# A change to a kernel

A Trainium2 kernel in raw Bass. Each change is traced through the code before it is run; then its result is given, and at the end why.

## The inputs

From the reference program:

~~~python
kernel_name = 'mk_lm_tower_d1_tok_ids4096_r4_ae824a'
~~~

The reference program's inputs, by name, type and shape:

~~~text
x: int32 [4, 1024]
mask_BS_i1_0: int32 [4, 1024]
mask_BS_i0_1: int32 [4, 1024]
L0_tok_weight: float32 [8000, 1024]
L0_tok_lora_A_cl: float32 [8000, 128]
L0_tok_lora_B_cl: float32 [128, 1024]
L0_tok_lora_A_lm: float32 [8000, 128]
L0_tok_lora_B_lm: float32 [128, 1024]
L0_tok_lora_A_cl_prime: float32 [8000, 128]
L0_tok_lora_B_cl_prime: float32 [128, 1024]
L0_attn_Wq: float32 [1024, 1024]
L0_attn_Wk: float32 [256, 1024]
L0_attn_Wv: float32 [256, 1024]
L0_attn_Wo: float32 [1024, 1024]
L0_ffn_up: float32 [16, 64, 256]
L0_ffn_down: float32 [16, 256, 64]
L0_ffn_perm: int32 [1024]
~~~

## The kernel

This version passes the check below. Parts that the changes do not touch are left out, as marked.

~~~python
import concourse.bass as bass
from concourse import mybir
from contextlib import ExitStack
F32 = mybir.dt.float32
F32R = mybir.dt.float32r
I32 = mybir.dt.int32
ALU = mybir.AluOpType
ACT = mybir.ActivationFunctionType
AX_X = mybir.AxisListType.X
P = 128
B, S, D = 4, 1024, 1024
V, R = 8000, 128
NH, NKV = 32, 8
HD = D // NH
GQ = NH // NKV
T = S // P
KT = D // P
H = S // 2
FH, FD, FM = 16, 64, 256
# ... lines 20 to 23 left out
C_B, C_V, C_M, C_O, C_U, NCHUNK = 0, 4, 6, 16, 24, 28
# ... lines 25 to 42 left out
def plan(first):
# ... lines 44 to 48 left out
    total, k, done, spent = sum(sum(x) for x in work[begin:]), 0, 0, 0
    result = []
    for n in range(NSTEP):
        row = []
        for x in work[n]:
            here = []
            while n >= begin and k < NUSE and done * total <= spent * sum(cost):
                here.append(k)
                done += cost[k]
                k += 1
            row.append(here)
            if n >= begin:
                spent += x
        result.append(row)
# ... lines 63 to 68 stand in the diff
    qh, kt = STEPS[n]
    q0 = max(H * qh, P * kt)
    return q0, H * (qh + 1) - q0
PLAN = {first: plan(first) for first in (False, True)}
START = [[], []] + [list(range(NUSE * n // 10, NUSE * (n + 1) // 10)) for n in range(10)]
def program(nc, ids, mask1, mask0, table_w, table_a1, table_a23, chunks, down, cos, sin, perm_up, perm_down, out):
    with ExitStack() as ctx:
        def sb(name, shape, dt=F32):
            return ctx.enter_context(nc.sbuf_tensor(name, shape, dt))
        def sem(name):
            return ctx.enter_context(nc.semaphore(name))
# ... lines 80 to 85 left out
        x_lo = sb("x_lo", [P, KT, S], F32R)
# ... lines 87 to 96 left out
        rden = sb("rden", [P, H // HD, HD])
        a_own = sb("a_own", [P, 2, 3 * R], F32R)
        rcol = sb("rcol", [P, H // HD, 1])
        ident = sb("ident", [P, P])
# ... lines 101 to 103 left out
        stats = sb("stats", [P, T, 2, 6])
        mv = sb("mv", [P, T, 2])
        ve = sb("ve", [P, T])
        sd = sb("sd", [P, T])
        rstd = sb("rstd", [P, T])
# ... lines 109 to 113 left out
        idx_raw = sb("idx_raw", [P, 3, B * T], I32)
        idx_neg = sb("idx_neg", [P, 3, B * T], I32)
        idx_all = sb("idx_all", [P, 3, B * T + T // 2], I32)
        w_now = sb("w_now", [P, T], I32)
        a_now = sb("a_now", [P, 2, 2, T // 2], I32)
        pu = sb("pu", [P, FH], I32)
        pd = sb("pd", [P, FH // 2], I32)
        ps = ctx.enter_context(nc.psum_tensor("ps", [P, 8, 512], F32))
        r_lo = attn[:].bitcast(F32R)
        attn_flat = attn[:].rearrange("p u n -> p (u n)")
        a_rows = [attn_flat[:, 0:3 * R], attn_flat[:, 3 * R:6 * R], rden[:].rearrange("p c i -> p (c i)")[:, 0:3 * R],
                  vg[:].rearrange("p u t n -> p (u t n)")[:, 0:3 * R]]
# ... lines 126 to 134 stand in the diff
        down_sb = v_all[:].rearrange("p t n -> p (t n)")
        z_sb = x_hi[:].bitcast(F32)
        def hi(s):
            return ring[:, 2 * s, :]
        def lo(s):
            return ring[:, 2 * s + 1, :]
        def slot(c):
            if c < C_V:
                return b_w[:, c, 0, :], b_w[:, c, 1, :], 768
            if c == C_V + 1:
                return kst[:, 0, :], kst[:, 1, :], 1024
            s = {C_V: 3, C_M: 2, C_M + 1: 3}[c]
            return hi(s), lo(s), 1024
        def f32(ap):
            return ap.bitcast(F32)
# ... lines 150 to 157 left out
        w_lo = sem("w_lo")
        idx_cp = sem("idx_cp")
        w_in = [sem(f"w_in{u}") for u in range(4)]
        a_in = [sem(f"a_in{u}") for u in range(4)]
        at_ps = sem("at_ps")
        at_hi = sem("at_hi")
        at_lo = sem("at_lo")
        emb_ps = sem("emb_ps")
        h_set = sem("h_set")
        st_set = sem("st_set")
        mv_set = sem("mv_set")
        ln_ve = sem("ln_ve")
        ln_sd = sem("ln_sd")
        ln_nw = sem("ln_nw")
        y_set = sem("y_set")
# ... lines 173 to 180 left out
        p_swap = sem("p_swap")
        p_add = sem("p_add")
# ... lines 183 to 202 left out
        o_lo = sem("o_lo")
        op_ps = sem("op_ps")
        op_set = sem("op_set")
        y_out = sem("y_out")
        down_in = sem("down_in")
        t_in = [sem(f"t_in{u}") for u in range(4)]
        up_ps = sem("up_ps")
        gel_set = sem("gel_set")
        dn_ps = sem("dn_ps")
        dn_set = sem("dn_set")
        z_out = [sem(f"z_out{u}") for u in range(2)]
# ... lines 214 to 220 stand in the diff
        gate_pe = sem("gate_pe")
        gate_sp = sem("gate_sp")
        block = ctx.enter_context(nc.Block())
        @block.sync
        def _(sp):
# ... lines 226 to 232 stand in the diff
                gate(w_lo, b * NCHUNK + c + 1)
                sp.dma_start(raw[:, u, :], chunks[bass.ds(c, 1), :, :].rearrange("o p n -> (o p) n")).then_inc(raw_in[u], 16)
            def load_group(b, g, u, x):
                cols = slice(H * x, H * x + H)
                for row, half in ((0, 0), (1, 1), (2, 0)):
                    sp.dma_start(f32(ring[HD * row:HD * row + HD, 4 * u:4 * u + GQ, cols]),
                                 qk_dram[half, bass.ds((2 + g) * P, P), cols].rearrange("(j d) n -> d j n", d=HD)).then_inc(qk_in[u][x], 16)
                for row, half in ((0, 0), (1, 0), (2, 1)):
                    sp.dma_start(f32(kst[HD * row:HD * row + HD, u, cols]),
                                 qk_dram[half, bass.ds(g * HD, HD), cols]).then_inc(qk_in[u][x], 16)
            def max_rows(gi, u, x):
                gate(mx_rd, gi * NUSE + USES.index(("T", x)) + 3)
                sp.dma_start(m_dram[0, u, x, :, :], f32(m_hi[:, x, :])).then_inc(m_st, 16)
                sp.dma_start(m_dram[1, u, x, :, :], f32(m_lo[:, x, :])).then_inc(m_st, 16)
# ... lines 247 to 250 left out
            for c in range(C_M):
                load_chunk(0, c, c % 2)
                if c == 1:
                    for dst, src in ((cos_sb[:], cos), (sin_sb[:], sin), (pu[:], perm_up), (pd[:], perm_down)):
                        sp.dma_start(dst, src).then_inc(tables_in, 16)
            with sp.Fori(0, B) as b:
                for c in range(C_M, 10):
                    load_chunk(b, c, c % 2)
                def store(m):
                    for hf in range(2):
                        gate(p_lo, (b * MT + m) * 2 + hf + 3)
                        for x, src in ((0, r_hi), (1, r_lo)):
                            sp.dma_start(qk_dram[x, bass.ds(m * P, P), H * hf:H * hf + H], f32(src[:, hf, :])).then_inc(p_out[hf], 16)
# ... lines 264 to 299 left out
                sp.dma_start(down_sb, down).then_inc(down_in, 16)
                with sp.Fori(0, 4) as n:
                    for u in range(2):
                        load_chunk(b, n * 2 + u + 20, u)
                with sp.Fori(0, T) as t:
                    gate(y_lo, (b * 2 + 1) * T + t + 3)
                    for x, src in enumerate((x_hi, x_lo)):
                        sp.dma_start(y_dram[D * x:D * x + D, bass.ds(t * P, P)].rearrange("(k p) n -> p k n", p=P),
                                     f32(src[:, :, bass.ds(t * P, P)])).then_inc(y_out, 16)
                for c in range(C_M):
                    load_chunk(b + 1, c, c % 2)
                gate(y_out, (b + 1) * (32 * T))
                for u in range(2):
                    gate(z_out[u], (b + 1) * (16 * FH // 4))
# ... lines 314 to 324 stand in the diff
            pool.sem_inc(p_lo, 2)
            pool.sem_inc(o_lo, 2)
            pool.memset(ident[:], 0.0).then_inc(consts, 1)
            scratch = attn[:, 0, 0:P]
            pool.memset(scratch, 0.0).then_inc(consts, 1)
            pool.memset(ones[:], 1.0).then_inc(consts, 1)
            pool.wait_ge(consts, 3)
            pool.affine_select(out=ident[:], in_=ident[:], compare_op=ALU.not_equal, fill=1.0, base=0,
# ... lines 333 to 336 left out
            pool.tensor_copy(ident_r[:], ident[:]).then_inc(consts, 1)
# ... lines 338 to 340 left out
            def gate(s, value):
                pool.wait_ge(s, value)
                pool.sem_inc(gate_pool, 1)
            def split_lo(b, c, s, u):
                gate(w_hi, b * NCHUNK + c + 1)
                pool.tensor_tensor(lo(s), raw[:, u, :], f32(hi(s)), ALU.subtract).then_inc(w_lo, 1)
            def first_lo(b, c):
                dst_hi, dst_lo, n = slot(c)
                gate(w_hi, b * NCHUNK + c + 1)
                pool.tensor_tensor(dst_lo, raw[:, c % 2, 0:n], f32(dst_hi), ALU.subtract).then_inc(w_lo, 1)
            def lora_rows(t):
                u = t % 4
                for dst, table, k in ((a_rows[u][:, 0:R], table_a1, 0), (a_rows[u][:, R:3 * R], table_a23, 1)):
                    pool.indirect_dma_start(dst, None, table, bass.IndirectOffsetOnAxis(ap=a_now[:, t // 4, k, u:u + 1], axis=0)).then_inc(a_in[u], 16)
            pool.tensor_copy(a_now[:, 0, :, :], idx_all[:, 1:3, 0:T // 2]).then_inc(idx_cp, 1)
            pool.wait_ge(idx_cp, 1)
            for t in range(4):
                lora_rows(t)
            for c in range(C_M):
                first_lo(0, c)
            with pool.Fori(0, B) as b:
# ... lines 362 to 369 stand in the diff
                    if t < 4:
                        gate(at_ps, b * T + t + 1)
                        lora_rows(t + 4)
                for c in (C_M, C_M + 1):
                    first_lo(b, c)
                gate(v_ps, (b + 1) * T)
                gate(w_lo, b * NCHUNK + 8 + 2)
                pool.memset(f32(kst[96:98, :, :]), 1.0).then_inc(k_ones, 1)
                gate(k_ones, b + 1)
                def rotated_lo(m, hf):
                    gate(p_hi, (b * MT + m) * 2 + hf + 1)
                    pool.tensor_tensor(r_lo[:, hf, :], r_cos[:, hf, :], f32(r_hi[:, hf, :]), ALU.subtract).then_inc(p_lo, 1)
                with pool.Fori(0, MT // 2 - 1) as mm:
# ... lines 383 to 389 left out
                def values(g, u):
                    pool.tensor_copy(vg[:, u, :, :], v_all[:, :, bass.ds(g * HD, HD)]).then_inc(vg_set, 1)
# ... lines 392 to 409 left out
                def split_attn(g, qh):
# ... lines 411 to 414 left out
                    pool.tensor_tensor(col, attn[:, qh, :], f32(src), ALU.subtract).then_inc(o_lo, 1)
# ... lines 416 to 425 left out
                with pool.Fori(0, 2) as nn:
# ... lines 427 to 430 left out
                pool.tensor_copy(a_now[:, 0, :, :], idx_all[:, 1:3, bass.ds((b + 1) * T, T // 2)]).then_inc(idx_cp, 1)
                gate(idx_cp, b * 3 + 4)
                def gather(hh):
                    pool.indirect_dma_start(f32(x_lo[:, hh % 4, :]), None, y_dram, bass.IndirectOffsetOnAxis(ap=pu[:, hh:hh + 1], axis=0)).then_inc(t_in[hh % 4], 16)
                for hh in range(4):
                    gather(hh)
# ... lines 437 to 449 stand in the diff
                    first_lo(b + 1, c)
            for u in range(4):
                pool.wait_ge(a_in[u], (2 * B + 1) * 32)
        @block.scalar
        def _(act):
            act.sem_inc(v_set, 4)
            act.sem_inc(e_set, 1)
            act.sem_inc(gel_set, 2)
            def gate(s, value):
                act.wait_ge(s, value)
                act.sem_inc(gate_act, 1)
            def split_hi(b, pair, s, u):
                gate(raw_in[u], (b * (NCHUNK // 2) + pair + 1) * 16)
                act.activation(hi(s), raw[:, u, :], ACT.Copy).then_inc(w_hi, 1)
            def first_hi(b, c):
                dst_hi, _, n = slot(c)
                gate(raw_in[c % 2], (b * (NCHUNK // 2) + c // 2 + 1) * 16)
                act.activation(dst_hi, raw[:, c % 2, 0:n], ACT.Copy).then_inc(w_hi, 1)
            def root(ln, t):
                gate(ln_ve, ln * T + t + 1)
                act.activation(sd[:, t:t + 1], ve[:, t:t + 1], ACT.Sqrt).then_inc(ln_sd, 1)
# ... lines 471 to 489 stand in the diff
                act.wait_ge(emb_ps, (b + 1) * T)
                first_hi(b, C_M)
                for t in range(T):
                    act.wait_ge(v_ps, b * T + t + 1)
                    act.activation(v_all[:, t, :], ps[:, V_BANKS[t % 4], 0:NKV * HD], ACT.Copy).then_inc(v_set, 1)
                    if t in V_TURNS:
                        stream_hi(ln, V_TURNS[t], 6)
                first_hi(b, C_M + 1)
                def rotated_hi(m, hf):
                    gate(p_add, (b * MT + m) * 2 + hf + 1)
                    act.wait_ge(p_out[hf], (b * MT + m + 1) * 32)
                    act.activation(r_hi[:, hf, :], r_cos[:, hf, :], ACT.Copy).then_inc(p_hi, 1)
                with act.Fori(0, MT // 2 - 1) as mm:
# ... lines 503 to 507 left out
                for u in range(2):
                    rotated_hi(MT - 2 + u, 0)
                    rotated_hi(MT - 2 + u, 1)
                def group(g, first=False, last=False):
# ... lines 512 to 518 stand in the diff
                        if n == 2 and not first:
                            attn_hi(g - 1, 1)
                        if n == 6:
                            attn_hi(g, 0)
                        if last and n in (4, 5):
                            split_hi(b, C_O // 2, n - 4, n - 4)
                def attn_hi(g, qh):
                    gate(o_nm, (b * NKV + g) * 2 + qh + 2)
                    act.activation(x_hi[:, bass.ds(g, 1), H * qh:H * qh + H].rearrange("p o n -> p (o n)"),
                                   attn[:, qh, :], ACT.Copy).then_inc(o_hi, 1)
                group(0, first=True)
                with act.Fori(0, 3) as gg:
# ... lines 531 to 534 left out
                gate(st_ps, (b + 1) * (NKV * NSTEP))
# ... lines 536 to 542 left out
                ln = b * 2 + 1
                for t in range(T + 2):
                    if t < T:
                        root(ln, t)
                    else:
# ... lines 548 to 565 stand in the diff
            dve.sem_inc(h_set, 2)
            dve.sem_inc(y_lo, 2)
            dve.sem_inc(p_out[0], 32)
            dve.sem_inc(p_out[1], 32)
# ... lines 570 to 576 stand in the diff
                dve.sem_inc(gate_dve, 1)
            chain = [0]
            def link(ins):
                chain[0] += 1
# ... lines 581 to 584 left out
            link(v.tensor_tensor(idx_raw[:, 1, :], idx_raw[:, 1, :], idx_raw[:, 0, :], ALU.mult))
            link(v.tensor_tensor(idx_raw[:, 2, :], idx_raw[:, 2, :], idx_raw[:, 0, :], ALU.mult))
            link(v.tensor_scalar(idx_neg[:], idx_raw[:], 0, V, ALU.is_lt, ALU.mult))
            link(v.tensor_tensor(idx_raw[:], idx_raw[:], idx_neg[:], ALU.add))
            link(v.memset(idx_all[:, :, B * T:B * T + T // 2], 0))
# ... lines 590 to 642 stand in the diff
                    fill = list(between)
                    def one():
                        if fill:
                            maximum(0, 0, fill.pop(0))
                    r = (b * MT + m) * 2 + hf
                    gate(p_lo, r + 1)
                    gate(p_ps, r + 1)
                    bank = ps[:, 2 * u + hf, :]
                    v.tensor_tensor(r_sin[:, hf, :], bank, sin_sb[:, H * hf:H * hf + H], ALU.mult).then_inc(p_sin, 1)
# ... lines 652 to 662 stand in the diff
                    gi = b * NKV + g
                    bank = ps[:, 6 + k % 2, :]
                    if USES[k][0] == "P":
                        _, qt, kh, w, j, heads = USES[k]
# ... lines 667 to 675 left out
                    else:
# ... lines 677 to 680 left out
                        v.tensor_tensor(m_lo[:, x, :], bank[0:MROWS, 0:P], f32(m_hi[:, x, :]), ALU.subtract).then_inc(mx_rd, 1)
                def normalise_attn(g, qh, between=()):
                    fill = list(between)
                    def one():
# ... lines 685 to 689 left out
                    v.transpose(rden[:].rearrange("p c i -> p (c i)"), ps[:, 5, :]).then_inc(o_rd, 1)
                    one()
                    gate(o_rd, k * 3 + 1)
                    v.reciprocal(rcol[:], rden[:, :, 0:1]).then_inc(o_rd, 1)
                    one()
                    gate(o_rd, k * 3 + 2)
                    v.transpose(rden[:], rcol[:].to_broadcast([P, H // HD, HD])).then_inc(o_rd, 1)
                    one()
                    gate(o_rd, k * 3 + 3)
                    v.tensor_tensor(attn[:, qh, :], ps[:, 4, :], rden[:].rearrange("p c i -> p (c i)"), ALU.mult).then_inc(o_nm, 1)
# ... lines 700 to 717 left out
                group(0, 0, first=True)
                with dve.Fori(0, 3) as gg:
                    group(gg * 2 + 1, 1)
                    group(gg * 2 + 2, 0)
                group(7, 1, last=True)
                normalise_attn(7, 1)
                def add_output(n, t, bank):
                    cols = h[:, t, bass.ds(n * 256, 256)]
                    gate(op_ps, (b * 4 + n) * T + t + 1)
                    v.tensor_tensor(cols, ps[:, bank, 0:256], cols, ALU.add).then_inc(op_set, 1)
# ... lines 728 to 753 stand in the diff
            def gate(s, value):
                pe.wait_ge(s, value)
                pe.sem_inc(gate_pe, 1)
            pe.wait_ge(consts, 7)
            def halves(lhs_hi, lhs_lo, rhs_hi, rhs_lo):
                return ((lhs_hi, rhs_hi), (lhs_lo, rhs_hi), (lhs_hi, rhs_lo))
            def turn_stream(ln, t, pair, ahead):
                n = ln * T + t
                pe.wait_ge(y_set, n + 1)
                pe.wait_ge(y_lo, n + 3 - ahead)
# ... lines 764 to 798 stand in the diff
                        pe.wait_ge(h_set, (b + 1) * T + 2)
                    pe.wait_ge(y_lo, b * 2 * T + t + 3)
                    pe.wait_ge(v_set, b * T + t + 1)
                    wv = ((hi(3), lo(3)), (kst[:, 0, :], kst[:, 1, :]))
                    terms = [(l, r) for k in range(KT) for l, r in halves(
                        x_hi[:, k, P * t:P * t + P], x_lo[:, k, P * t:P * t + P],
                        *(w[:, 256 * (k % 4):256 * (k % 4) + 256] for w in wv[k // 4]))]
                    for k, (l, r) in enumerate(terms):
                        last = mm_(ps[:, V_BANKS[t % 4], 0:256], l, r, start=k == 0, stop=k == len(terms) - 1)
                    last.then_inc(v_ps, 1)
                    if t in V_TURNS:
                        turn_stream(b * 2, V_TURNS[t], 6, 1)
                gate(v_set, b * T + 6 + 4)
                def projection(m, u, hf, uses=()):
                    r = (b * MT + m) * 2 + hf
                    pe.wait_ge(p_lo, r + 1)
                    terms = [(l, rr) for k in range(KT) for l, rr in halves(
                        hi(2 + u)[:, P * k:P * k + P], lo(2 + u)[:, P * k:P * k + P],
                        x_hi[:, k, H * hf:H * hf + H], x_lo[:, k, H * hf:H * hf + H])]
                    for k, (l, rr) in enumerate(terms):
                        last = mm_(ps[:, 2 * u + hf, :], l, rr, start=k == 0, stop=k == len(terms) - 1)
                        if k % 6 == 2 and k // 6 < len(uses):
                            maximum(0, 0, uses[k // 6], 0)
                    last.then_inc(p_ps, 1)
                def maximum(g, u, k, half):
                    gi = b * NKV + g
                    bank = ps[:, 6 + k % 2, :]
                    if USES[k][0] == "P":
                        _, qt, kh, w, j0, heads = USES[k]
                        n = before(k)
                        if n == 0:
                            pe.wait_ge(qk_in[u][0], (b * (NKV // 2) + half + 1) * 96)
                        if n == FIRST:
                            pe.wait_ge(qk_in[u][1], (b * (NKV // 2) + half + 1) * 96)
                        pe.wait_ge(mx_rd, gi * NUSE + k + 1)
                        for j in range(heads):
                            last = mm_(bank[:, w * j:w * j + w], ring[0:96, 4 * u + j0 + j, P * qt:P * qt + P], kst[0:96, u, H * kh:H * kh + w],
                                       start=True, stop=True)
                        if kh == qt // 4:
                            for j in range(heads):
                                last = mm_(bank[:, w * j + w - P:w * j + w], ident_r[:], causal[:], start=False, stop=True, skip_group_check=True)
                        last.then_inc(mx_ps, 1)
                    else:
# ... lines 842 to 844 left out
                        nc.tensor.transpose(bank[0:MROWS, 0:P], negm[:, u, x, :], ident[:]).then_inc(m_ps, 1)
                with pe.Fori(0, 2) as mm:
                    for u in range(2):
                        pe.wait_ge(w_lo, b * NCHUNK + C_M + mm * 2 + u + 1 + 2)
# ... lines 849 to 852 left out
                for n in range(12):
                    m, u, hf = 4 + n // 2, n // 2 % 2, n % 2
                    if hf == 0:
                        pe.wait_ge(w_lo, b * NCHUNK + C_M + m + 1 + 2)
# ... lines 857 to 859 left out
                def scores(g, u, n, own, half):
# ... lines 861 to 865 left out
                    if half == 0 and n == 4:
                        pe.wait_ge(qk_in[u][1], (b * (NKV // 2) + own + 1) * 96)
                    if half == 0:
                        pe.wait_ge(e_set, gi * NSTEP + n + 1)
                    for j in (2 * half, 2 * half + 1):
                        last = mm_(ps[:, j, 0:w], kst[0:98, u, P * kt:P * kt + P], ring[0:98, 4 * u + j, q0:q0 + w], start=True, stop=True)
                    if half == 1:
                        last.then_inc(st_ps, 1)
                def weighted(g, u, n, sums):
# ... lines 875 to 887 left out
                    for j in range(GQ):
                        last = mm_(ps[HD * j:HD * j + HD, bank, c0:c0 + w], lhs, work[:, n % 3, j, 0:w],
                                   start=kt == 0, stop=kt == 4 * qh + 3, skip_group_check=True)
                    if sums and kt == 4 * qh + 3:
                        last.then_inc(o_ps, 1)
                def group(g, u, own, half, first=False, last=False):
                    for n in range(NSTEP):
# ... lines 895 to 899 left out
                        for pair in range(2):
                            maxima()
                            scores(g, u, n, own, pair)
                        for m in WEIGHTED[n]:
                            for sums in (False, True):
# ... lines 905 to 907 left out
                                elif not first:
                                    weighted(g - 1, 1 - u, NSTEP + m, sums)
                        maxima()
                group(0, 0, 0, 0, first=True)
                with pe.Fori(0, 3) as gg:
                    group(gg * 2 + 1, 1, gg, gg + 1)
                    group(gg * 2 + 2, 0, gg + 1, gg + 1)
                group(7, 1, 3, 4, last=True)
# ... lines 916 to 922 stand in the diff
                        x_hi[:, k, P * t:P * t + P], x_lo[:, k, P * t:P * t + P],
                        hi(2 * nu + k // 4)[:, 256 * (k % 4):256 * (k % 4) + 256],
                        lo(2 * nu + k // 4)[:, 256 * (k % 4):256 * (k % 4) + 256])]
                    for k, (l, r) in enumerate(terms):
                        last = mm_(ps[:, bank, 0:256], l, r, start=k == 0, stop=k == len(terms) - 1)
                    last.then_inc(op_ps, 1)
# ... lines 929 to 934 stand in the diff
                    output(3, 1, t, t % 4, t + 1 if t < 4 else t + 5)
                    if t >= 2:
                        turn_stream(b * 2 + 1, t - 2, 4 + 2 * (t % 2), 2)
                for t in (T - 2, T - 1):
                    turn_stream(b * 2 + 1, t, 4 + 2 * (t % 2), 2)
# ... lines 940 to 971 stand in the diff
    return w.reshape(k, P, n, rows).transpose(2, 1, 0, 3).reshape(n, P, k * rows)
def kernel(**inputs):
    import numpy as np
    import concourse.bacc as bacc
    from concourse.bass_utils import run_bass_kernel_spmd as run
    a = {k: np.asarray(v) for k, v in inputs.items()}
    def columns(x):
        return np.ascontiguousarray(x.reshape(B * T, P).T)
# ... lines 980 to 989 left out
    up = a["L0_ffn_up"].reshape(4, 4, FD, FM).transpose(0, 2, 1, 3).reshape(4, FD, 4 * FM)
    up = np.concatenate([up, up], 1)
    chunks = np.concatenate([b_chunks, wv, wk, wq, wo, up], 0)
    down = a["L0_ffn_down"].reshape(FH, 2, P, FD).transpose(2, 0, 1, 3).reshape(P, FH * 2 * FD)
    inv = (np.float32(1.0) / np.float32(10000.0) ** (np.arange(0, HD, 2, dtype=np.float32) / np.float32(HD))).astype(np.float32)
# ... lines 995 to 1008 left out
    for name, arr in arrays.items():
        arr = np.ascontiguousarray(arr)
        feeds[f"{name}_dram"] = arr
        aps.append(nc.dram_tensor(f"{name}_dram", arr.shape, mybir.dt.from_np(arr.dtype), kind="ExternalInput").ap())
# ... lines 1013 to 1016 left out
~~~

## The check

Each version is built for the chip and then run in the instruction-level simulator with its race detector on. The run must end, and the outputs must be finite and agree with the reference within bounds. A version can fail by a data race, a semaphore race, a deadlock, NaN or inf, wrong values, a read of memory that it has not written, or a refusal by the build. The simulator fills memory that was never written with NaN and refuses most reads of bytes that still belong to an earlier tile.

## Change 1, to the kernel above

~~~diff
--- before.py
+++ after.py
@@ -63,6 +63,7 @@
     result[-1][-1] += range(k, NUSE)
     return result
 IDLE = 1500
+F_PAIRS = [6, 0]
 V_BANKS = [0, 1, 4, 5]
 V_TURNS = {0: T - 2, 3: T - 1}
 def step_range(n):
@@ -126,9 +127,9 @@
         a_t = [a_own[:], r_hi[:].rearrange("p u n -> p (u n)")[:, 0:6 * R].rearrange("p (x n) -> p x n", x=2)]
         flat = work[:].rearrange("p a j n -> p (a j n)")
         y = flat[:, 2048:4096].rearrange("p (u n) -> p u n", u=2)
-        r_cos = flat[:, 3072:4096].rearrange("p (u n) -> p u n", u=2)
-        r_sin = flat[:, 4096:5120].rearrange("p (u n) -> p u n", u=2)
-        r_swap = flat[:, 5120:6144].rearrange("p (u n) -> p u n", u=2)
+        r_cos = flat[:, 4096:5120].rearrange("p (u n) -> p u n", u=2)
+        r_sin = flat[:, 5120:6144].rearrange("p (u n) -> p u n", u=2)
+        r_swap = rden[:].rearrange("p c i -> p (c i)")
         gel = flat[:, 0:4096].rearrange("p (a m n) -> p a m n", a=4, m=2)
         d_out = flat[:, 4096:6144].rearrange("p (u n) -> p u n", u=2)
         b_w = ring[:, 0:6, :].rearrange("p a n -> p (a n)").rearrange("p (c x n) -> p c x n", c=4, x=2)
@@ -214,7 +215,7 @@
         z_in = [sem(f"z_in{x}") for x in range(4)]
         f_ps = sem("f_ps")
         f_set = sem("f_set")
-        stored = sem("stored")
+        stored = [sem(f"stored{x}") for x in range(4)]
         gate_pool = sem("gate_pool")
         gate_act = sem("gate_act")
         gate_dve = sem("gate_dve")
@@ -226,7 +227,8 @@
             def gate(s, value):
                 sp.wait_ge(s, value)
                 sp.sem_inc(gate_sp, 1)
-            sp.sem_inc(stored, 16 * T)
+            for x in range(4):
+                sp.sem_inc(stored[x], 32)
             for dst, src in ((idx_raw[:, 0, :], ids), (idx_raw[:, 1, :], mask1), (idx_raw[:, 2, :], mask0)):
                 sp.dma_start(dst, src).then_inc(loaded, 16)
             def load_chunk(b, c, u):
@@ -314,11 +316,11 @@
                 for x in range(4):
                     cols = slice(2 * P * x, 2 * P * x + 2 * P)
                     sp.dma_start(z_sb[:, :, cols], z_dram[:, cols].rearrange("(k p) n -> p k n", p=P)).then_inc(z_in[x], 16)
-                with sp.Fori(0, T) as t:
+                for t in range(T):
                     gate(f_set, b * T + t + 3)
-                    sp.dma_start(out[bass.ds((b * T + t) * P, P), :],
-                                 h[:, bass.ds(t, 1), :].rearrange("p o n -> p (o n)")).then_inc(stored, 16)
-            sp.wait_ge(stored, 16 * (B + 1) * T)
+                    sp.dma_start(out[bass.ds((b * T + t) * P, P), :], h[:, t, :]).then_inc(stored[t // 2], 16)
+            for x in range(4):
+                sp.wait_ge(stored[x], 32 * (B + 1))
         @block.gpsimd
         def _(pool):
             pool.sem_inc(w_lo, 2)
@@ -362,8 +364,9 @@
                 pool.tensor_copy(w_now[:], idx_all[:, 0, bass.ds(b * T, T)]).then_inc(idx_cp, 1)
                 pool.tensor_copy(a_now[:, 1, :, :], idx_all[:, 1:3, bass.ds(b * T + T // 2, T // 2)]).then_inc(idx_cp, 1)
                 gate(idx_cp, b * 3 + 3)
-                gate(stored, (b + 1) * (16 * T))
                 for t in range(T):
+                    if t % 2 == 0:
+                        gate(stored[t // 2], (b + 1) * 32)
                     if t >= 4:
                         gate(h_set, b * T + t - 4 + 3)
                     pool.indirect_dma_start(h[:, t, :], None, table_w, bass.IndirectOffsetOnAxis(ap=w_now[:, t:t + 1], axis=0)).then_inc(w_in[t % 4], 16)
@@ -437,13 +440,13 @@
                 for pp in range(FH // 2):
                     for hh in (2 * pp, 2 * pp + 1):
                         if hh + 4 < FH:
-                            gate(up_ps, b * (2 * FH) + hh * 2 + 2)
+                            gate(up_ps, (b * (FH // 2) + pp) * 4 + 3 + hh % 2)
                             gather(hh + 4)
                     if 2 <= pp < 6:
                         lora_rows(pp - 2)
                     for c in {3: (0,), 5: (1,), 6: (2,), 7: (3,)}.get(pp, ()):
                         first_lo(b + 1, c)
-                    gate(dn_set, b * (FH // 2) + pp + 3)
+                    gate(dn_set, (b * (FH // 2) + pp + 1) * 2 + 4)
                     pool.indirect_dma_start(z_dram, bass.IndirectOffsetOnAxis(ap=pd[:, pp:pp + 1], axis=0),
                                             d_out[:, pp % 2, :], None).then_inc(z_out[pp % 2], 16)
                 for c in range(C_V, C_M):
@@ -471,19 +474,21 @@
             def stream_hi(ln, t, pair):
                 gate(y_ps, ln * T + t + 1)
                 act.activation(x_hi[:, :, P * t:P * t + P], ps[:, pair:pair + 2, :].rearrange("p a (k n) -> p (a k) n", n=P), ACT.Copy).then_inc(y_hi, 1)
-            for c in range(C_M):
+            def lora_hi(b, t):
+                gate(at_ps, b * T + t + 1)
+                act.activation(a_t[t % 2][:, 0, :], ps[:, t % 2, 0:3 * R], ACT.Copy).then_inc(at_hi, 1)
+            for c in range(C_V):
+                first_hi(0, c)
+            for t in range(2):
+                lora_hi(0, t)
+            for c in range(C_V, C_M):
                 first_hi(0, c)
             with act.Fori(0, B) as b:
-                def lora_hi(t):
-                    act.wait_ge(at_ps, b * T + t + 1)
-                    act.activation(a_t[t % 2][:, 0, :], ps[:, t % 2, 0:3 * R], ACT.Copy).then_inc(at_hi, 1)
                 ln = b * 2
-                lora_hi(0)
-                for t in range(T):
-                    if t < T - 1:
-                        lora_hi(t + 1)
-                    if t >= 1:
-                        root(ln, t - 1)
+                for t in range(1, T):
+                    if 1 < t + 1 < T:
+                        lora_hi(b, t + 1)
+                    root(ln, t - 1)
                     if t >= 2:
                         stream_hi(ln, t - 2, 6)
                 root(ln, T - 1)
@@ -512,7 +517,7 @@
                     gi = b * NKV + g
                     for n in range(NSTEP):
                         w = step_range(n)[1]
-                        if first and n == 1:
+                        if first and n == 2:
                             gate(p_lo, (b + 1) * (2 * MT) + 2)
                         act.wait_ge(st_ps, gi * NSTEP + n + 1)
                         act.activation(work[:, n % 3, :, 0:w], ps[:, 0:GQ, 0:w], ACT.Exp, scale=SCALE).then_inc(e_set, 1)
@@ -548,18 +553,22 @@
                         next_hi(26 + t - T)
                     if t >= 2:
                         stream_hi(ln, t - 2, 4 + 2 * (t % 2))
-                for hh in range(FH):
-                    for c, done in {5: ((0, 3),), 9: ((1, 7),), 12: ((2, 11),), 13: ((3, 11),)}.get(hh, ()):
-                        gate(up_ps, b * (2 * FH) + 2 * done + 2)
+                for pp in range(FH // 2):
+                    for c, done in {3: ((0, 2),), 5: ((1, 4),), 6: ((2, 6),), 7: ((3, 6),)}.get(pp, ()):
+                        gate(up_ps, (b * (FH // 2) + done) * 4)
                         first_hi(b + 1, c)
                     for hf in range(2):
-                        act.wait_ge(up_ps, b * (2 * FH) + 2 * hh + hf + 1)
-                        if hh >= 2 and hf == 0:
-                            act.wait_ge(dn_ps, b * (FH // 2) + hh // 2)
-                        act.activation(gel[:, 2 * (hh % 2) + hf, :, :], ps[:, 2 * hf:2 * hf + 2, :], ACT.Gelu).then_inc(gel_set, 1)
+                        for e in range(2):
+                            n = (b * (FH // 2) + pp) * 4 + 2 * hf + e
+                            act.wait_ge(up_ps, n + 1)
+                            if pp and e == 0:
+                                act.wait_ge(dn_ps, (b * (FH // 2) + pp - 1) * 2 + hf + 1)
+                            act.activation(gel[:, 2 * hf + e, :, :], ps[:, 2 * e:2 * e + 2, :], ACT.Gelu).then_inc(gel_set, 1)
                 gate(up_ps, (b + 1) * (2 * FH))
                 first_hi(b + 1, C_V)
                 first_hi(b + 1, C_V + 1)
+                for t in range(2):
+                    lora_hi(b + 1, t)
         @block.vector
         def _(dve):
             v = nc.vector
@@ -570,7 +579,7 @@
             dve.sem_inc(mx_rd, 2)
             dve.sem_inc(o_nm, 1)
             dve.sem_inc(op_set, 8)
-            dve.sem_inc(dn_set, 2)
+            dve.sem_inc(dn_set, 4)
             dve.sem_inc(f_set, 2)
             def gate(s, value):
                 dve.wait_ge(s, value)
@@ -590,53 +599,71 @@
             v.tensor_scalar(idx_all[:, :, 0:B * T], idx_raw[:], 0, V - 1, ALU.max, ALU.min).then_inc(idx_ok, 1)
             dve.wait_ge(tables_in, 4 * 16)
             v.tensor_scalar(pu[FD:P, :], pu[FD:P, :], D, None, ALU.add).then_inc(pu_set, 1)
-            def tile_stats(ln, t):
-                n = ln * T + t
-                for k in range(2):
-                    v.bn_stats(out=stats[:, t, k, :], in_=h[:, t, H * k:H * k + H]).then_inc(st_set, 1)
-                gate(st_set, n * 2 + 2)
+            def tile_stats(ln, t, k):
+                v.bn_stats(out=stats[:, t, k, :], in_=h[:, t, H * k:H * k + H]).then_inc(st_set, 1)
+            def tile_mean(ln, t):
+                gate(st_set, (ln * T + t) * 2 + 2)
                 v.bn_aggr(out=mv[:, t, :], in_=stats[:, t, :, :].rearrange("p k s -> p (k s)")).then_inc(mv_set, 1)
-                gate(mv_set, n + 1)
+            def tile_var(ln, t):
+                gate(mv_set, ln * T + t + 1)
                 v.tensor_scalar(ve[:, t:t + 1], mv[:, t, 1:2], EPS, None, ALU.add).then_inc(ln_ve, 1)
-            def normalise(ln, t):
+            def newton(ln, t, step):
                 n = ln * T + t
                 one, inv, nw = ve[:, t:t + 1], rstd[:, t:t + 1], nwt[:, t:t + 1]
-                gate(ln_sd, n + 1)
-                v.reciprocal(inv, sd[:, t:t + 1]).then_inc(ln_nw, 1)
-                gate(ln_nw, n * 4 + 1)
-                v.scalar_tensor_tensor(nw, inv, inv, one, ALU.mult, ALU.mult).then_inc(ln_nw, 1)
-                gate(ln_nw, n * 4 + 2)
-                v.tensor_scalar(nw, nw, -0.5, 1.5, ALU.mult, ALU.add).then_inc(ln_nw, 1)
-                gate(ln_nw, n * 4 + 3)
-                v.tensor_tensor(inv, inv, nw, ALU.mult).then_inc(ln_nw, 1)
-                gate(ln_nw, n * 4 + 4)
-                v.tensor_scalar(y[:, t % 2, :], h[:, t, :], mv[:, t, 0:1], inv, ALU.subtract, ALU.mult).then_inc(y_set, 1)
+                if step == 0:
+                    gate(ln_sd, n + 1)
+                    v.reciprocal(inv, sd[:, t:t + 1]).then_inc(ln_nw, 1)
+                    return
+                gate(ln_nw, n * 4 + step)
+                if step == 1:
+                    v.scalar_tensor_tensor(nw, inv, inv, one, ALU.mult, ALU.mult).then_inc(ln_nw, 1)
+                if step == 2:
+                    v.tensor_scalar(nw, nw, -0.5, 1.5, ALU.mult, ALU.add).then_inc(ln_nw, 1)
+                if step == 3:
+                    v.tensor_tensor(inv, inv, nw, ALU.mult).then_inc(ln_nw, 1)
+            def normalise(ln, t):
+                gate(ln_nw, (ln * T + t) * 4 + 4)
+                v.tensor_scalar(y[:, t % 2, :], h[:, t, :], mv[:, t, 0:1], rstd[:, t:t + 1], ALU.subtract, ALU.mult).then_inc(y_set, 1)
+            def layernorm_step(ln, t, extra=None):
+                small = [lambda k=k: newton(ln, t - 1, k) for k in range(4)] if t >= 1 else [lambda: None] * 4
+                big = []
+                if t < T:
+                    big = [lambda: tile_stats(ln, t, 0), lambda: tile_stats(ln, t, 1)]
+                if extra:
+                    big.append(extra)
+                for k in range(4):
+                    small[k]()
+                    if big:
+                        big.pop(0)()
+                if t < T:
+                    tile_mean(ln, t)
+                if t >= 1:
+                    normalise(ln, t - 1)
+                if t < T:
+                    tile_var(ln, t)
             def stream_lo(ln, t, pair):
                 gate(y_hi, ln * T + t + 1)
                 cols = slice(P * t, P * t + P)
                 v.tensor_tensor(x_lo[:, :, cols], ps[:, pair:pair + 2, :].rearrange("p a (k n) -> p (a k) n", n=P),
                                 f32(x_hi[:, :, cols]), ALU.subtract).then_inc(y_lo, 1)
+            def lora_lo(b, t):
+                gate(at_hi, b * T + t + 1)
+                v.tensor_tensor(a_t[t % 2][:, 1, :], ps[:, t % 2, 0:3 * R], f32(a_t[t % 2][:, 0, :]), ALU.subtract).then_inc(at_lo, 1)
+            for t in range(2):
+                lora_lo(0, t)
             with dve.Fori(0, B) as b:
-                def lora_lo(t):
-                    u = t % 2
-                    gate(at_hi, b * T + t + 1)
-                    v.tensor_tensor(a_t[u][:, 1, :], ps[:, u, 0:3 * R], f32(a_t[u][:, 0, :]), ALU.subtract).then_inc(at_lo, 1)
-                lora_lo(0)
-                lora_lo(1)
-                for t in range(T):
+                for t in range(T + 1):
                     n = b * T + t
-                    gate(w_in[t % 4], (b * 2 + t // 4 + 1) * 16)
-                    gate(emb_ps, n + 1)
-                    pair = 2 + 2 * (t % 2)
-                    v.scalar_tensor_tensor(h[:, t, :], ps[:, pair:pair + 2, :].rearrange("p a n -> p (a n)"), 2.0, h[:, t, :],
-                                           ALU.mult, ALU.add).then_inc(h_set, 1)
-                    gate(h_set, n + 3)
-                    tile_stats(b * 2, t)
-                    if t + 2 < T:
-                        lora_lo(t + 2)
-                    if t >= 2:
-                        stream_lo(b * 2, t - 2, 6)
-                    normalise(b * 2, t)
+                    if t >= 3:
+                        stream_lo(b * 2, t - 3, 6)
+                    if t < T:
+                        gate(w_in[t % 4], (b * 2 + t // 4 + 1) * 16)
+                        gate(emb_ps, n + 1)
+                        two = 2 + 2 * (t % 2)
+                        v.scalar_tensor_tensor(h[:, t, :], ps[:, two:two + 2, :].rearrange("p a n -> p (a n)"), 2.0, h[:, t, :],
+                                               ALU.mult, ALU.add).then_inc(h_set, 1)
+                        gate(h_set, n + 3)
+                    layernorm_step(b * 2, t, (lambda: lora_lo(b, t + 2)) if t + 2 < T else None)
                 for t in (T - 2, T - 1):
                     stream_lo(b * 2, t, 6)
                 def rotate(m, u, hf, between=()):
@@ -652,11 +679,11 @@
                     v.tensor_tensor(r_cos[:, hf, :], bank, cos_sb[:, H * hf:H * hf + H], ALU.mult).then_inc(p_cos, 1)
                     one()
                     gate(p_sin, r + 1)
-                    v.stream_shuffle(r_swap[:, hf, :], r_sin[:, hf, :], [i ^ 1 for i in range(32)]).then_inc(p_swap, 1)
+                    v.stream_shuffle(r_swap, r_sin[:, hf, :], [i ^ 1 for i in range(32)]).then_inc(p_swap, 1)
                     one()
                     gate(p_cos, r + 1)
                     gate(p_swap, r + 1)
-                    v.tensor_tensor(r_cos[:, hf, :], r_cos[:, hf, :], r_swap[:, hf, :], ALU.add).then_inc(p_add, 1)
+                    v.tensor_tensor(r_cos[:, hf, :], r_cos[:, hf, :], r_swap, ALU.add).then_inc(p_add, 1)
                     while fill:
                         one()
                 def maximum(g, u, k):
@@ -728,26 +755,29 @@
                 with dve.Fori(0, 3) as n:
                     for t in range(T):
                         add_output(n, t, t)
-                for t in range(T):
-                    add_output(3, t, t % 4)
-                    gate(op_set, (b * 4 + 3) * T + t + 1 + 8)
-                    tile_stats(b * 2 + 1, t)
-                    if t >= 2:
-                        stream_lo(b * 2 + 1, t - 2, 4 + 2 * (t % 2))
-                    normalise(b * 2 + 1, t)
+                for t in range(T + 1):
+                    if t >= 3:
+                        stream_lo(b * 2 + 1, t - 3, 4 + 2 * ((t - 3) % 2))
+                    if t < T:
+                        add_output(3, t, t % 4)
+                        gate(op_set, (b * 4 + 3) * T + t + 1 + 8)
+                    layernorm_step(b * 2 + 1, t)
                 for t in (T - 2, T - 1):
                     stream_lo(b * 2 + 1, t, 4 + 2 * (t % 2))
                 for pp in range(FH // 2):
                     u = pp % 2
                     if pp >= 2:
                         gate(z_out[u], (b * (FH // 4) + pp // 2) * 16)
-                    gate(dn_ps, b * (FH // 2) + pp + 1)
-                    v.tensor_copy(d_out[:, u, :], ps[:, 4 + 2 * u:6 + 2 * u, :].rearrange("p a n -> p (a n)")).then_inc(dn_set, 1)
+                    for hf in range(2):
+                        gate(dn_ps, (b * (FH // 2) + pp) * 2 + hf + 1)
+                        v.tensor_copy(d_out[:, u, H * hf:H * hf + H], ps[:, 4 + 2 * u + hf, :]).then_inc(dn_set, 1)
+                for t in range(2):
+                    lora_lo(b + 1, t)
                 with dve.Fori(0, T // 2) as tt:
                     for u in range(2):
                         row = h[:, bass.ds(tt * 2 + u, 1), :].rearrange("p o n -> p (o n)")
                         gate(f_ps, b * T + tt * 2 + u + 1)
-                        v.tensor_tensor(row, ps[:, 2 * u:2 * u + 2, :].rearrange("p a n -> p (a n)"), row, ALU.add).then_inc(f_set, 1)
+                        v.tensor_tensor(row, ps[:, F_PAIRS[u]:F_PAIRS[u] + 2, :].rearrange("p a n -> p (a n)"), row, ALU.add).then_inc(f_set, 1)
         @block.tensor
         def _(pe):
             mm_ = nc.tensor.matmul
@@ -764,35 +794,39 @@
                 for k in range(KT):
                     last = nc.tensor.transpose(ps[:, pair + k // 4, P * (k % 4):P * (k % 4) + P], y[:, t % 2, P * k:P * k + P], ident[:])
                 last.then_inc(y_ps, 1)
+            def turn_rows(b, t):
+                pe.wait_ge(a_in[t % 4], (b * 2 + t // 4 + 1) * 32)
+                for k in range(3):
+                    last = nc.tensor.transpose(ps[:, t % 2, R * k:R * k + R], a_rows[t % 4][:, R * k:R * k + R], ident[:])
+                last.then_inc(at_ps, 1)
+            def embed(b, t):
+                u = t % 2
+                n = b * T + t
+                pe.wait_ge(at_lo, n + 1)
+                pe.wait_ge(h_set, n + 1)
+                for c in range(4):
+                    dst = ps[:, 2 + 2 * u + c // 2, 256 * (c % 2):256 * (c % 2) + 256]
+                    terms = [(l, r) for k in range(3) for l, r in halves(
+                        a_t[u][:, 0, R * k:R * k + R], a_t[u][:, 1, R * k:R * k + R],
+                        b_w[:, c, 0, 256 * k:256 * k + 256], b_w[:, c, 1, 256 * k:256 * k + 256])]
+                    for k, (l, r) in enumerate(terms):
+                        last = mm_(dst, l, r, start=k == 0, stop=k == len(terms) - 1)
+                last.then_inc(emb_ps, 1)
+            def first_tiles(b):
+                turn_rows(b, 0)
+                turn_rows(b, 1)
+                pe.wait_ge(w_lo, b * NCHUNK + C_V + 2)
+                embed(b, 0)
+                embed(b, 1)
+            first_tiles(0)
             with pe.Fori(0, B) as b:
-                def turn_rows(t):
-                    pe.wait_ge(a_in[t % 4], (b * 2 + t // 4 + 1) * 32)
-                    for k in range(3):
-                        last = nc.tensor.transpose(ps[:, t % 2, R * k:R * k + R], a_rows[t % 4][:, R * k:R * k + R], ident[:])
-                    last.then_inc(at_ps, 1)
-                def embed(t):
-                    u = t % 2
-                    n = b * T + t
-                    pe.wait_ge(at_lo, n + 1)
-                    pe.wait_ge(h_set, n + 1)
-                    for c in range(4):
-                        dst = ps[:, 2 + 2 * u + c // 2, 256 * (c % 2):256 * (c % 2) + 256]
-                        terms = [(l, r) for k in range(3) for l, r in halves(
-                            a_t[u][:, 0, R * k:R * k + R], a_t[u][:, 1, R * k:R * k + R],
-                            b_w[:, c, 0, 256 * k:256 * k + 256], b_w[:, c, 1, 256 * k:256 * k + 256])]
-                        for k, (l, r) in enumerate(terms):
-                            last = mm_(dst, l, r, start=k == 0, stop=k == len(terms) - 1)
-                    last.then_inc(emb_ps, 1)
-                pe.wait_ge(f_set, b * T + 1)
-                turn_rows(0)
                 pe.wait_ge(f_set, b * T + 2)
-                pe.wait_ge(w_lo, b * NCHUNK + C_V + 2)
-                for t in range(T):
+                turn_rows(b, 2)
+                for t in range(2, T):
                     if t < T - 1:
-                        turn_rows(t + 1)
-                    embed(t)
-                    if t >= 2:
-                        turn_stream(b * 2, t - 2, 6, 1)
+                        turn_rows(b, t + 1)
+                    embed(b, t)
+                    turn_stream(b * 2, t - 2, 6, 1)
                 pe.wait_ge(w_lo, b * NCHUNK + C_M + 2)
                 for t in range(T):
                     if t == 2:
@@ -916,7 +950,7 @@
                 for n in (NSTEP - 2, NSTEP - 1):
                     weighted(7, 1, n, False)
                     weighted(7, 1, n, True)
-                gate(o_lo, (b + 1) * (2 * NKV) + 2)
+                gate(o_lo, (b + 1) * (2 * NKV) + 1)
                 def output(n, nu, t, bank, read):
                     pe.wait_ge(op_set, (b * 4 + n) * T + read)
                     terms = [(l, r) for k in range(KT) for l, r in halves(
@@ -929,6 +963,8 @@
                 for n in range(3):
                     pe.wait_ge(w_lo, b * NCHUNK + C_O + n * 2 + 2 + 2)
                     for t in range(T):
+                        if n == 0 and t == 4:
+                            pe.wait_ge(o_lo, (b + 1) * (2 * NKV) + 2)
                         output(n, n % 2, t, t, t + 1)
                 pe.wait_ge(w_lo, b * NCHUNK + C_O + 6 + 2 + 2)
                 for t in range(T):
@@ -940,32 +976,45 @@
                 pe.wait_ge(y_lo, (b * 2 + 2) * T + 2)
                 pe.wait_ge(down_in, (b + 1) * 16)
                 pe.wait_ge(w_lo, b * NCHUNK + NCHUNK + 2)
-                for pp in range(FH // 2):
+                def up(pp, hf):
                     for e in range(2):
                         hh = 2 * pp + e
-                        pe.wait_ge(t_in[hh % 4], (b * (FH // 4) + hh // 4 + 1) * 16)
-                        for hf in range(2):
-                            pe.wait_ge(gel_set, b * (2 * FH) + 2 * hh + hf + 1)
-                            for m in range(2):
-                                w0 = FM * (hh % 4) + P * m
-                                for k, w in enumerate((hi(hh // 4), lo(hh // 4))):
-                                    last = mm_(ps[:, 2 * hf + m, :], w[:, w0:w0 + P], x_lo[:, hh % 4, H * hf:H * hf + H], start=k == 0, stop=k == 1)
-                            last.then_inc(up_ps, 1)
-                    pe.wait_ge(dn_set, b * (FH // 2) + pp + 1)
-                    pe.wait_ge(gel_set, b * (2 * FH) + 4 * pp + 4 + 2)
-                    for hf in range(2):
+                        if hf == 0:
+                            pe.wait_ge(t_in[hh % 4], (b * (FH // 4) + hh // 4 + 1) * 16)
+                        pe.wait_ge(gel_set, (b * (FH // 2) + pp) * 4 + 2 * hf + e + 1)
                         for m in range(2):
-                            for e in range(2):
-                                w0 = ((2 * pp + e) * 2 + m) * FD
-                                last = mm_(ps[FD * e:FD * e + FD, 4 + 2 * (pp % 2) + hf, :], down_sb[:, w0:w0 + FD],
-                                           gel[:, 2 * e + hf, m, :], start=m == 0, stop=m == 1, skip_group_check=True)
+                            w0 = FM * (hh % 4) + P * m
+                            for k, w in enumerate((hi(hh // 4), lo(hh // 4))):
+                                last = mm_(ps[:, 2 * e + m, :], w[:, w0:w0 + P], x_lo[:, hh % 4, H * hf:H * hf + H], start=k == 0, stop=k == 1)
+                        last.then_inc(up_ps, 1)
+                def downward(pp, hf):
+                    n = (b * (FH // 2) + pp) * 2 + hf
+                    pe.wait_ge(dn_set, n + 1)
+                    pe.wait_ge(gel_set, (b * (FH // 2) + pp) * 4 + 2 * hf + 4)
+                    for m in range(2):
+                        for e in range(2):
+                            w0 = ((2 * pp + e) * 2 + m) * FD
+                            last = mm_(ps[FD * e:FD * e + FD, 4 + 2 * (pp % 2) + hf, :], down_sb[:, w0:w0 + FD],
+                                       gel[:, 2 * hf + e, m, :], start=m == 0, stop=m == 1, skip_group_check=True)
                     last.then_inc(dn_ps, 1)
+                for pp in range(FH // 2):
+                    up(pp, 0)
+                    if pp:
+                        downward(pp - 1, 1)
+                    up(pp, 1)
+                    downward(pp, 0)
+                downward(FH // 2 - 1, 1)
+                pe.wait_ge(gel_set, (b + 1) * (2 * FH) + 2)
+                pe.wait_ge(dn_set, (b + 1) * FH + 2)
+                first_tiles(b + 1)
+                pe.wait_ge(at_lo, (b + 1) * T + 2)
+                pe.wait_ge(dn_set, (b + 1) * FH + 4)
                 for t in range(T):
                     if t % 2 == 0:
                         pe.wait_ge(z_in[t // 2], (b + 1) * 16)
                     pe.wait_ge(f_set, b * T + t + 1)
                     for k in range(KT):
-                        last = nc.tensor.transpose(ps[:, 2 * (t % 2) + k // 4, P * (k % 4):P * (k % 4) + P], z_sb[:, k, P * t:P * t + P], ident[:])
+                        last = nc.tensor.transpose(ps[:, F_PAIRS[t % 2] + k // 4, P * (k % 4):P * (k % 4) + P], z_sb[:, k, P * t:P * t + P], ident[:])
                     last.then_inc(f_ps, 1)
 def _tiles(w, rows):
     k, n = w.shape[0] // P, w.shape[1] // rows
~~~

### Trace

1. Hunks in order.
- `F_PAIRS = [6, 0]`: PSUM pairs of the final transposes.
- `r_cos` moves to flat 4096:5120 and `r_sin` to 5120:6144; `r_swap` becomes all of `rden`, one [P,512] for both halves.
- `stored` splits into four semaphores; the SP output loop is unrolled and the pool gates per row pair.
- Pool FFN gates on `up_ps` and `dn_set` are renumbered.
- ACT: `lora_hi` for tiles 0 and 1 moves before the loop and to the end of the body; the group gate moves from n==1 to n==2; the gelu order is by pair, half, head.
- DVE: `dn_set` seed 4, layernorm split into interleaved steps, `stream_lo` one step later, `lora_lo` moved, half-width `d_out` copies.
- PE: `first_tiles` hoisted, `o_lo` wait split, up/downward interleaved, F banks changed.

2. Overlay. `work` is three slots of 2048 columns. Slot 1 is `y` (2048:4096); slot 2 now holds `r_cos` and `r_sin`. Does exp destroy `r_cos`? Exp n=2 is the first write of slot 2, and `if first and n == 2: gate(p_lo, (b + 1) * (2 * MT) + 2)` needs every `rotated_lo` (seed 2). Exp n=1 covers only `y`, whose transposes precede the scores on PE. `d_out` shares slot 2: SP gates `z_out` before loading `z_in`, PE waits `z_in`, DVE waits `f_ps`, so the scatters have landed before the next rotate.

3. `r_swap` on `rden`: 16*32 = 512 columns, matching `bank`. Shuffle r+1 overwrites what add r reads; both are DVE, whose queue is strict FIFO, and `gate(p_sin, r + 1)` in the next rotate waits on a DVE multiply issued after that add. The read after write is held by `gate(p_swap, r + 1)`. `rden` is also `a_rows[2]`: row set 6 is read by `turn_rows(b, 6)` before `embed(6)`, and DVE has passed `emb_ps` for tile 7 before rotating. Row set 2 of b+1 is gathered at pp=4, after `normalise_attn(7,1)`. No overlap remains.

4. `stored[x]`: seed 32, two DMAs of 16 per batch. The pool at batch b waits (b+1)*32: at b=0 only the seed, at b=1 64, both stores. The end waits 32*(B+1). Full sums only, so an intermediate count of two DMAs in flight is never used.

5. FFN counts. `up` order per pair is (hf0,e0),(hf0,e1),(hf1,e0),(hf1,e1). `up` waits 4pp+2hf+e+1 against seed 2, so the gelu two back is finished: the same bank pair 2e. At pp=1, hf0, e0 it needs three gelus, the third being (pp0,hf1,e0), the last reader of banks 0,1. `downward` waits 4pp+2hf+4, meaning 4pp+2hf+2 gelus: both heads of that half. `dn_set` n+1 with seed 4 means copies through n-4, and the bank 4+2*(pp%2)+hf repeats every four. `gel[:, 2*hf+e]` is rewritten after `dn_ps` (pp-1)*2+hf+1, the same half of the previous pair.

6. Pool gather: 4pp+3+hh%2 is exactly the second-half read of head hh. The scatter gate (pp+1)*2+4 is both halves of pp copied. `b_w` chunks: c=0 covers ring rows 0,1 (heads 0..3, two pairs), c=1 rows 1,2 (four pairs), c=2 and c=3 rows 3..5 (six pairs): `done` 2,4,6,6 agree.

7. Could FFN deadlock? Pool at pp waits for downward(pp,1), issued on PE after up(pp+1,0), which needs heads 2pp+2 and 2pp+3, gathered at pool pp-1. ACT at pp=6 needs up through pair 5 and raw chunk 2, which needs w_lo of chunk 0 (pool pp=3). ACT at pp=7 needs chunk 1 (pool pp=5). Pool pp=5 needs downward(5,1), reached at PE pp=6 with ACT's pair 5 done. At pp=7 `up(7,0)` needs 27 and 28 gelus, all pairs through 6. The chain advances.

8. `first_tiles(b+1)`. `gel_set` (b+1)*32+2 means all gelus: banks 0..3 free. `dn_set` (b+1)*16+2 means all copies but pp=7's two: banks 4,5 free for `embed(b+1,1)`. F uses 6,7 and 0,1 after `at_lo` +2 and `dn_set` +4. The four `w_lo` chunks come at pool pp≤7. `lora_hi(b+1)` follows `first_hi` of C_V and C_V+1, whose raw loads need chunks 2 and 3 lo: no dependence on F. On the last trip the extra rows are the `a_in` total (2B+1)*32, and `h_set` B*T+2 is already there. `a_t[1]` lies in `r_hi`, whose store feeds loads used long before; the lines gating those loads are left out.

9. Next batch: `f_set` b*T+2 means all F adds, so bank 0 (`turn_rows(b,2)`) and pair 6 are free. `embed(b,2)` needs h tile 0.

10. LN1 trips. DVE step t has `stream_lo(t-3)`, h add, newton(t-1) interleaved with stats(t), `lora_lo(t+2)`. Step 0: `lora_lo(2)` needs ACT t=1 `lora_hi(2)`, from `turn_rows(b,2)`. Step 2: `lora_lo(4)` needs ACT t=3, hence stream_hi(0) at ACT t=2, hence PE t=2's turn_stream(0), needing normalise(0) from DVE step 1 and at_lo 3 from step 0. Step 3's stream_lo(0) needs the same transpose. Step 5: `lora_lo(7)` needs ACT t=6, so stream_hi(3), whose transpose needs y_lo through tile 2 (step 5's start). Step 8: stream_lo(5), newton(7) from `root(ln, T - 1)`. Tiles 6,7 follow in V_TURNS.

11. `y[t%2]`: normalise(t-1) overwrites tile t-3 after `stream_lo(t-3)` waited `y_hi`, hence after its transpose. Newton gates n*4+step count in tile order; `sd` comes from `ln_sd`, and `tile_var` precedes it. `big` pops three items within four slots.

12. LN2: pairs 4+2*((t-3)%2) match PE's pair for tile t-3. turn_stream(t-2) needs lo through t-4, done at DVE step t-1. ACT iteration t-1's root comes from DVE step t-1, then stream_hi(t-3), then DVE step t. No cycle.

13. `o_lo` +1 with seed 2 leaves only one split outstanding, (7,1) in columns 512 up if the pool ends with it (the call lines are left out). Outputs t<4 read columns below 512 and banks 0..3; t==4 waits +2 before bank 4, which `normalise_attn(7,1)` reads. `last.then_inc(o_ps, 1)` stands before those outputs.

14. Weighing: no fault found. The riskiest access is `embed(b+1,1)` into banks 4,5 while pp=7 copies drain 6,7, closed by `pe.wait_ge(dn_set, (b + 1) * FH + 2)`. Remaining doubt lies in the omitted lines and the shared `rden`. The forecast is a pass.

Verdict before the run: it passes the check (chance of passing: 83 in 100).

### Result

The version passed the check.

## Why change 1 passed

A near version deadlocked:

~~~text
DeadlockException: Deadlock detected!
simulate(): machine quiescent with 27 timeline(s) still parked — deadlock:
  core 0 I-101: parked on SemWait { wait: SyncWait { sync_type: semaphore, id: 109, ant_name: Some("w_lo"), wait_mode: sem_ge_reg, wait_value: None, wait_reg: Some("SP_tmp_98") }, receive_overhead_ns: 0 }
  core 0 I-1061: parked on SemWait { wait: SyncWait { sync_type: semaphore, id: 108, ant_name: Some("w_hi"), wait_mode: sem_ge_reg, wait_value: None, wait_reg: Some("Pool_tmp_1058") }, receive_overhead_ns: 8 }
[cut]
~~~

From that version to this one:

~~~diff
--- before.py
+++ after.py
@@ -625,5 +625,5 @@
                 gate(ln_nw, (ln * T + t) * 4 + 4)
                 v.tensor_scalar(y[:, t % 2, :], h[:, t, :], mv[:, t, 0:1], rstd[:, t:t + 1], ALU.subtract, ALU.mult).then_inc(y_set, 1)
-            def layernorm_step(ln, t, pair, extra=None):
+            def layernorm_step(ln, t, extra=None):
                 small = [lambda k=k: newton(ln, t - 1, k) for k in range(4)] if t >= 1 else [lambda: None] * 4
                 big = []
@@ -632,6 +632,4 @@
                 if extra:
                     big.append(extra)
-                if t >= 3:
-                    big.append(lambda: stream_lo(ln, t - 3, pair(t - 3)))
                 for k in range(4):
                     small[k]()
@@ -657,4 +655,6 @@
                 for t in range(T + 1):
                     n = b * T + t
+                    if t >= 3:
+                        stream_lo(b * 2, t - 3, 6)
                     if t < T:
                         gate(w_in[t % 4], (b * 2 + t // 4 + 1) * 16)
@@ -664,5 +664,5 @@
                                                ALU.mult, ALU.add).then_inc(h_set, 1)
                         gate(h_set, n + 3)
-                    layernorm_step(b * 2, t, lambda t: 6, (lambda: lora_lo(b, t + 2)) if t + 2 < T else None)
+                    layernorm_step(b * 2, t, (lambda: lora_lo(b, t + 2)) if t + 2 < T else None)
                 for t in (T - 2, T - 1):
                     stream_lo(b * 2, t, 6)
@@ -757,8 +757,10 @@
                         add_output(n, t, t)
                 for t in range(T + 1):
+                    if t >= 3:
+                        stream_lo(b * 2 + 1, t - 3, 4 + 2 * ((t - 3) % 2))
                     if t < T:
                         add_output(3, t, t % 4)
                         gate(op_set, (b * 4 + 3) * T + t + 1 + 8)
-                    layernorm_step(b * 2 + 1, t, lambda t: 4 + 2 * (t % 2))
+                    layernorm_step(b * 2 + 1, t)
                 for t in (T - 2, T - 1):
                     stream_lo(b * 2 + 1, t, 4 + 2 * (t % 2))
~~~

The tight place is the first layernorm. `lora_lo(b, t + 2)` waits for `lora_hi`, hence for `turn_rows(b, t + 2)`, which PE issues in iteration t+1, after iteration t's `turn_stream(b * 2, t - 2, 6, 1)`. That transpose waits for `y_lo` through tile t-3. So `stream_lo` of tile t-3 must precede `lora_lo` of tile t+2 in DVE's queue. The line `stream_lo(b * 2, t - 3, 6)` at the head of step t puts it there.

The near version appended it to `big` behind `extra`. At b=0, t=3, DVE waits in `lora_lo(5)` for `at_hi` 6; ACT stands ahead of `lora_hi(5)`, in `stream_hi` of tile 1, and waits for `y_ps` 2; PE waits in `turn_stream` of tile 1, which would give it, for `y_lo` 3. The seed gives 2, and `stream_lo(0)`, the only supplier of the third, stands behind `lora_lo(5)`.

The message names `w_lo` on SP and `w_hi` on Pool. These are likely victims: ACT's `first_hi(b, C_M)` comes after all the embeddings, so Pool lacks `w_hi` and SP lacks `w_lo`. The cut message does not print the `y_lo`/`at_hi` pair.

The rule, that each engine's stream meets its waits in order, rests on the code's order and on the Trainium skill's PSUM page, by which ACT's and DVE's queues are strict FIFO and PE's matmuls run in program order.

The trace in hindsight. The forecast was right. Step 10 decided it: it has `lora_lo(7)` in step 5 need a transpose that "needs y_lo through tile 2 (step 5's start)". Recounted, PE waits for `y_lo` 5, seed 2 leaves three tiles, and tile 2's `stream_lo` does open step 5. That is the order the near version broke, first at step 3.

Step 14 ranked a PSUM access as riskiest, while the near version's run broke step 10's order.

Step 13 said the pool's last call was left out; step 8 said the same of the lines gating the loads that `r_hi`'s store feeds. The pass settles both doubts, and the shared `rden`, for the simulator only; a chip is not run.

To carry over. When DVE work is interleaved across tiles, follow each wait through ACT and PE back to DVE, and check that the increment it ends in is issued ahead of that wait in DVE's own queue.
